# A change to a kernel

A Trainium2 kernel in Tile for eight cores. Each change is traced through the code before it is run; then its result is given, and at the end why.

## The inputs

From the reference program:

~~~python
kernel_name = 'mk_decoder_preln_d1_seqx_r8_fc4bb7'
~~~

The reference program's inputs, by name, type and shape, before any split over the cores:

~~~text
x: bfloat16 [32, 128, 128]
ctx_1024: bfloat16 [32, 77, 128]
L0_attn_Wq: bfloat16 [128, 128]
L0_attn_bq: bfloat16 [128]
L0_attn_Wk: bfloat16 [128, 128]
L0_attn_bk: bfloat16 [128]
L0_attn_Wv: bfloat16 [128, 128]
L0_attn_bv: bfloat16 [128]
L0_attn_Wo: bfloat16 [128, 128]
L0_attn_bo: bfloat16 [128]
L0_attn_m: bfloat16 [16]
L0_xattn_fm_w: bfloat16 [8, 8]
L0_xattn_fm_b: bfloat16 [8]
L0_xattn_fc_w: bfloat16 [128, 256]
L0_xattn_fc_b: bfloat16 [128]
L0_ffn_router_w: bfloat16 [16, 128]
L0_ffn_gate_up_proj: bfloat16 [16, 128, 256]
L0_ffn_down_proj: bfloat16 [16, 128, 128]
L0_ffn_shared_gate_w: bfloat16 [512, 128]
L0_ffn_shared_up_w: bfloat16 [512, 128]
L0_ffn_shared_down_w: bfloat16 [128, 512]
~~~

## The kernel

This version passes the check below. Lines that stand in the diff are not repeated here, as marked.

~~~python
from concourse import mybir
import concourse.bass as bass
AF = mybir.ActivationFunctionType
ALU = mybir.AluOpType
DT = mybir.dt
AX = mybir.AxisListType
F32, F16, BF16 = DT.float32, DT.float16, DT.bfloat16
B, T, D, H, K = 4, 128, 128, 16, 77
# ... lines 9 to 14 stand in the diff
def fv(ap, dims, off=0):
    return bass.AP(ap.tensor, ap.offset + off, [ap.ap[0]] + [list(d) for d in dims])
def kernel(tc, ins, outs):
    nc = tc.nc
    ins = {k: v[:] for k, v in ins.items()}
    x, ctxi = ins["x"], ins["ctx_1024"]
    V, S, P, G = nc.vector, nc.scalar, nc.tensor, nc.gpsimd
    out = outs[0][:]
    with tc.sbuf_pool(name="cst", bufs=1) as cp, tc.sbuf_pool(name="wk", bufs=1) as wp, \
            tc.psum_pool(name="ps", bufs=1) as ps:
        def ct(shape, dt, name):
            return cp.tile(shape, dt, name=name)
# ... lines 27 to 33 stand in the diff
        brow = ct([1, 3 * D], BF16, "brow")
        cx = ct([K, B, D], BF16, "cx")
        fmw = ct([8, 8], BF16, "fmw")
        fmb = ct([1, 8], BF16, "fmb")
        mrow = ct([1, H], BF16, "mrow")
        wo = ct([128, D], BF16, "wo")
        bo = ct([1, D], BF16, "bo")
        fcb = ct([1, D], BF16, "fcb")
        fcw = ct([128, 256], BF16, "fcw")
        rwt = ct([16, D], BF16, "rwt")
        sgw = ct([128, 4, D], BF16, "sgw")
        suw = ct([128, 4, D], BF16, "suw")
        sdw = ct([128, 4 * D], BF16, "sdw")
        wgu = ct([128, 16, 256], BF16, "wgu")
        wdn = ct([128, 16, 128], BF16, "wdn")
        dma = nc.sync.dma_start
        xr = x.rearrange("b t f -> t b f")
        dma(out=xt[0][:], in_=xr[:, 0:2, :])
        dma(out=xt[1][:], in_=xr[:, 2:4, :])
        for i, n in enumerate(("q", "k", "v")):
            nc.scalar.dma_start(out=wqkv[:, i * D:(i + 1) * D], in_=ins[f"L0_attn_W{n}"])
        for i, n in enumerate(("q", "k", "v")):
            dma(out=brow[:, i * D:(i + 1) * D], in_=ins[f"L0_attn_b{n}"].unsqueeze(0))
        dma(out=fmw[:], in_=ins["L0_xattn_fm_w"])
        dma(out=fmb[:], in_=ins["L0_xattn_fm_b"].unsqueeze(0))
        dma(out=mrow[:], in_=ins["L0_attn_m"].unsqueeze(0))
        dma(out=wo[:], in_=ins["L0_attn_Wo"])
        dma(out=cx[:], in_=ctxi.rearrange("b t f -> t b f"))
        dma(out=bo[:], in_=ins["L0_attn_bo"].unsqueeze(0))
        dma(out=fcb[:], in_=ins["L0_xattn_fc_b"].unsqueeze(0))
        dma(out=fcw[:], in_=ins["L0_xattn_fc_w"])
        dma(out=rwt[:], in_=ins["L0_ffn_router_w"])
        dma(out=sgw[:], in_=ins["L0_ffn_shared_gate_w"].rearrange("(c p) h -> p c h", p=128))
        dma(out=suw[:], in_=ins["L0_ffn_shared_up_w"].rearrange("(c p) h -> p c h", p=128))
# ... lines 68 to 77 stand in the diff
        idh = ct([128, 128], F16, "idh")
        V.tensor_copy(idh[:], identf[:])
# ... lines 80 to 127 stand in the diff
            nm = ct([1, H], F32, "nm")
            V.tensor_scalar(nm[:], mrow[:], -1.0, None, ALU.mult)
            am = ct([1, H], F32, "am")
            V.tensor_tensor(am[:], nm[:], mrow[:], ALU.min)
            S.activation(em[:], am[:], AF.Exp)
            e1 = ct([1, H], F32, "e1")
            V.tensor_scalar(e1[:], em[:], 1.0, None, ALU.add)
            r1 = ct([1, H], F32, "r1")
            V.reciprocal(r1[:], e1[:])
            pos = ct([1, H], F32, "pos")
            V.tensor_scalar(pos[:], mrow[:], 0.0, None, ALU.is_ge)
            om = ct([1, H], F32, "om")
            V.tensor_tensor(om[:], pos[:], em[:], ALU.max)
            sg = ct([1, H], F32, "sgm")
            V.tensor_tensor(sg[:], om[:], r1[:], ALU.mult)
            sm3 = ct([1, H], F32, "sm3")
            S.activation(sm3[:], sg[:], AF.Exp, scale=-lnn)
            scp = pm()
            P.matmul(scp[:, :H], ones32[0:1, :], sm3[:], start=True, stop=True)
            hs8 = ct([128, H], F32, "hs8")
            V.tensor_tensor(hs8[:], scp[:, :H], hm8[:], ALU.mult)
            V.tensor_copy(maskS[:], fv(hs8[:], [(1, 16), (0, 8)]))
        def prep_fm():
            fwp = pm((128, 1024), BF16)
            P.transpose(fwp[:8, :8], fmw[:], idb[:8, :8])
            fwT = ct([8, 16], BF16, "fwT")
            V.tensor_copy(fwT[:, 0:8], fwp[:8, :8])
            V.tensor_scalar(fwT[:, 8:16], fwp[:8, :8], -1.0, None, ALU.mult)
            rep = ct([8, 128], BF16, "rep")
            G.tensor_copy(fv(rep[:], [(8, 16), (1, 8)]), fv(idb[:8, :8], [(0, 16), (1, 8)]))
            brf = ct([1, 16], F32, "brf")
            G.tensor_copy(brf[:, 0:8], fmb[:])
            G.tensor_scalar(brf[:, 8:16], fmb[:], -1.0, None, ALU.mult)
            G.tensor_copy(browf[:], fv(brf[:], [(0, 16), (1, 16)]))
            wfp = pm()
            P.matmul(wfp[:, :16], rep[:], fwT[:], start=True, stop=True)
            wfs = ct([128, 16], F32, "wfs")
            V.tensor_copy(wfs[:], wfp[:, :16])
            V.tensor_tensor(wf[:], fv(wfs[:], [(0, 16), (1, 16)]), fv(hm8[:], [(1, 16), (0, 16)]), ALU.mult)
            bcp = pm()
            P.matmul(bcp[:, :1], browf[:, 0:8, :].rearrange("p h e -> p (h e)"), onesr[:, 0:1], start=True, stop=True)
            V.tensor_scalar(bcol[:], bcp[:, :1], -SH, None, ALU.add)
        def prep_cxT():
            tp = pa((128, 1024), BF16)
            for b in range(B):
                P.transpose(tp[:, b * 78:b * 78 + 77], cx[:, b, :], idb[:K, :K])
            V.tensor_copy(cxT[:], fv(tp[:], [(78, 4), (1, 77)]))
        def prep_k(g):
# ... lines 176 to 185 stand in the diff
                     skip_group_check=True)
            for j in range(2):
                b = b2 * 2 + j
                P.matmul(vp[:K, j * 256:(j + 1) * 256], cxT[:, b, :], wf2, start=False, stop=(j == 1),
                         skip_group_check=True)
            S.activation(vf[b2][:, :, :, 0:16], vp[:K, :].rearrange("p (b h e) -> p b h e", b=2, h=16),
                         AF.Exp, bias=mSH[:K, :])
        def prep_fcT():
            tp = pa((128, 1024), BF16)
            for c in range(2):
                P.transpose(tp[:, c * 128:(c + 1) * 128], fcw[:, c * 128:(c + 1) * 128], idb[:])
            P.transpose(tp[:, 256:272], rwt[:], idb[:16, :16])
            V.tensor_copy(fcT[:].rearrange("p c f -> p (c f)"), tp[:, 0:256])
            V.tensor_copy(rw[:], tp[:, 256:272])
        def prep_sw(k):
            src, dst, sc = ((sgw[:].rearrange("p c h -> p (c h)"), sgT, 1.0),
                            (suw[:].rearrange("p c h -> p (c h)"), suT, 1.0), (sdw[:], sdT, 1.0))[k]
            tp = pa((128, 1024), BF16)
            for c in range(4):
                P.transpose(tp[:, c * 128:(c + 1) * 128], src[:, c * 128:(c + 1) * 128], idb[:])
            S.activation(dst[:].rearrange("p c f -> p (c f)"), tp[:, 0:512], AF.Copy, scale=sc)
        R = [ps.tile([128, 2, D], F32, name=f"R{h}", bufs=1)[:] for h in range(2)]
        def ln_stats(src, name):
            st = wt([128, 2, 6], F32, name + "st")
            mv = wt([128, 2, 2], F32, name + "mv")
            for j in range(2):
                V.bn_stats(st[:, j, :], src[:, j, :])
            for j in range(2):
                V.bn_aggr(mv[:, j, :], st[:, j, :])
            return mv
        def rs_pool(mv, name):
            ve = wt([128, 2], F32, name + "lv")
            V.tensor_scalar(ve[:], mv[:, :, 1], 1e-5, None, ALU.add)
            rs = wt([128, 2], F32, name + "rs")
            G.tensor_tensor(rs[:], ve[:], nh[:, :2], ALU.pow)
            return rs
        def ln_norm(src, mv, rs, name):
            xn = wt([128, 2, D], F16, name + "xn")
            for j in range(2):
                V.tensor_scalar(xn[:, j, :], src[:, j, :], mv[:, j, 0:1], rs[:, j:j + 1], ALU.subtract, ALU.mult)
            return xn
        def tposed(src, name, eng=None):
            tp = pa((128, 1024), F16)
            for j in range(2):
                P.transpose(tp[:, j * 128:(j + 1) * 128], src[:, j, :], idh[:])
            o = wt([128, 256], F16, name)
            (eng or S.copy)(o[:], tp[:, :256])
# ... lines 233 to 263 stand in the diff
            for st in range(2):
                t1 = wt([128, 64], F32, f"nt1{st}")
                V.scalar_tensor_tensor(t1[:], n2c[:], -0.5, rn, ALU.mult, ALU.mult)
                t2 = wt([128, 64], F32, f"nt2{st}")
                V.tensor_tensor(t2[:], t1[:], rn, ALU.mult)
                r2 = wt([128, 64], F32, f"nr{st}")
# ... lines 270 to 367 stand in the diff
        def xfc(b):
            oh = ohs[b]
            ot = pa((128, 1024), F16)
            for g in range(2):
                P.transpose(ot[:, g * 128:(g + 1) * 128], oh[:, g * 8:(g + 1) * 8, :].rearrange("p h e -> p (h e)"),
                            idh[:])
            oT = wt([128, 256], F16, "oT")
            S.activation(oT[:], ot[:, :256], AF.Copy)
# ... lines 376 to 388 stand in the diff
                         skip_group_check=True)
            lgv = lg[:, :32].rearrange("p (b e) -> p b e", e=16)
            mx = wt([128, 2], F32, "mx")
            V.tensor_reduce(mx[:], lgv, AX.X, ALU.max)
            th = wt([128, 2], F32, "th")
            S.activation(th[:], mx[:], AF.Tanh, scale=0.5)
            oh1 = wt([128, 2, 16], F32, "oh1")
            V.tensor_tensor(oh1[:], lgv, fv(mx[:], [(1, 2), (0, 16)]), ALU.is_equal)
            ei = wt([128, 2, 16], F32, "ei")
            V.tensor_tensor(ei[:], oh1[:], fv(io[:], [(0, 2), (1, 16)]), ALU.mult)
            es = wt([128, 2], F16, "es")
            V.tensor_reduce(es[:], ei[:], AX.X, ALU.max)
            scr = wt([128, 2], F32, "scr")
            V.tensor_scalar(scr[:], th[:], 0.5, 0.5, ALU.mult, ALU.add)
# ... lines 403 to 474 stand in the diff
            with tc.collective(replica_groups=[list(range(8))], shared_outs=[every[:]], sems=1) as cc:
                (recv,) = cc.sems
                cc.remote_dma_broadcast_einops(every[:].rearrange("p r b f -> p r (b f)"),
                                               y[:].rearrange("p b f -> p (b f)"), remote_sem=recv,
                                               repeat="R p f -> S p R f")
                cc.wait_inc(recv, 16, acquire=[every[:]])
# ... lines 481 to 519 stand in the diff
~~~

## The check

Each version is built for the chip and then run in the instruction-level simulator with its race detector on. The run must end, and the outputs must be finite and agree with the reference within bounds. A version can fail by a data race, a semaphore race, a deadlock, NaN or inf, wrong values, a read of memory that it has not written, or a refusal by the build. The simulator fills memory that was never written with NaN and refuses most reads of bytes that still belong to an earlier tile. Tile gives a tile its slot at its first write; tiles of one tag take their slots in the order in which the code first writes them, while other ready work may be reordered; a deadlock over slots is found when the kernel is built.

## Change 1, to the kernel above

~~~diff
--- before.py
+++ after.py
@@ -9,6 +9,7 @@
 SHIFT_LN2 = 6
 SH = SHIFT_LN2 * 0.6931471805599453
 SSCALE = 2.0 ** (2 * SHIFT_LN2) / 128.0 ** 0.5
+OFFSET = 70.0
 def input_shard_spec():
     ax = ("core_a", "core_b", "hbm")
     return {"x": (ax, None, None), "ctx_1024": (ax, None, None)}
@@ -27,7 +28,9 @@
         def wt(shape, dt, name, bufs=2):
             return wp.tile(shape, dt, name=name, bufs=bufs)
         def pa(shape=(128, 512), dt=F32):
-            return ps.tile(list(shape), dt, name="pa", bufs=6, tag="pa")
+            return ps.tile(list(shape), dt, name="pa", bufs=2, tag="pa")
+        def pp():
+            return ps.tile([128, 2, 512], F32, name="pp", bufs=2, tag="pp")
         pm = pa
         xt = [ct([128, 2, D], BF16, f"xt{h}") for h in range(2)]
         wqkv = ct([128, 3 * D], BF16, "wqkv")
@@ -68,10 +71,16 @@
         dma(out=sdw[:], in_=ins["L0_ffn_shared_down_w"])
         dma(out=wgu[:], in_=ins["L0_ffn_gate_up_proj"].rearrange("e h f -> h e f"))
         dma(out=wdn[:], in_=ins["L0_ffn_down_proj"].rearrange("e f h -> f e h"))
+        ones32 = ct([128, 128], F32, "ones32")
+        V.memset(ones32[:], 1.0)
         onesr = ct([1, 128], BF16, "onesr")
         V.memset(onesr[:], 1.0)
-        ones32 = ct([128, 128], F32, "ones32")
-        V.memset(ones32[:], 1.0)
+        nh = ct([128, 4], F32, "nh")
+        V.memset(nh[:], -0.5)
+        offc = ct([128, 1], F32, "offc")
+        V.memset(offc[:], OFFSET)
+        warm = ct([128, 1], F32, "warm")
+        S.activation(warm[:], nh[:, 0:1], AF.Exp)
         identf = ct([128, 128], F32, "identf")
         G.affine_select(out=identf[:], in_=ones32[:], compare_op=ALU.is_equal, fill=0.0, base=0,
                         pattern=[[-1, 128]], channel_multiplier=1)
@@ -80,48 +89,38 @@
         idb = ct([128, 128], BF16, "idb")
         V.tensor_copy(idb[:], identf[:])
         hm8 = ct([128, H], F32, "hm8")
-        G.affine_select(out=hm8[:], in_=ones32[:, :H], compare_op=ALU.is_ge, fill=0.0, base=0,
-                        pattern=[[-8, H]], channel_multiplier=1)
-        G.affine_select(out=hm8[:], in_=hm8[:], compare_op=ALU.is_ge, fill=0.0, base=7,
-                        pattern=[[8, H]], channel_multiplier=-1)
         par = ct([128, 2], F32, "par")
         par8 = ct([128, 2, 4], F32, "par8")
-        for pr in range(2):
-            G.affine_select(out=par8[:, pr, :], in_=ones32[:, :4], compare_op=ALU.is_ge, fill=0.0,
-                            base=-16 * pr, pattern=[[-32, 4]], channel_multiplier=1)
-            G.affine_select(out=par8[:, pr, :], in_=par8[:, pr, :], compare_op=ALU.is_ge, fill=0.0,
-                            base=16 * pr + 15, pattern=[[32, 4]], channel_multiplier=-1)
-        sel4 = ct([128, 4, 4], F32, "sel4")
-        G.affine_select(out=sel4[:], in_=fv(ones32[:], [(4, 4), (1, 4)]), compare_op=ALU.is_equal, fill=0.0, base=0,
-                        pattern=[[-1, 4], [-32, 4]], channel_multiplier=1)
-        nh = ct([128, 4], F32, "nh")
-        V.memset(nh[:], -0.5)
         io = ct([128, 16], F32, "io")
-        G.iota(io[:], pattern=[[-1, 16]], base=16, channel_multiplier=0, allow_small_or_imprecise_dtypes=True)
-        negm = [ct([128, 4, 32], F16, f"negm{j}") for j in range(4)]
-        for j in range(4):
-            G.memset(negm[j][:].rearrange("p i s -> p (i s)"), 0.0)
         mSH = ct([128, 1], F32, "mSH")
-        G.memset(mSH[:], -SH)
         vf = [ct([K, 2, H, 17], F16, f"vf{h}") for h in range(2)]
-        for h in range(2):
-            G.memset(vf[h][:].rearrange("p b h e -> p (b h e)"), 2.0 ** -SHIFT_LN2)
         wf = ct([128, H, 16], BF16, "wf")
         wf2 = wf[:].rearrange("p h e -> p (h e)")
         bcol = ct([128, 1], F32, "bcol")
         browf = ct([1, 16, 16], BF16, "browf")
         maskS = ct([128, H, 8], F32, "maskS")
+        kf = [ct([128, B, K], F16, f"kf{g}") for g in range(2)]
         kblk = [ct([128, B, 2, K], F16, f"kb{g}") for g in range(2)]
-        sel = ct([128, 4, K], F16, "sel")
-        sels = ct([128, 4], F32, "sels")
         cxT = ct([128, B, K], BF16, "cxT")
         fcT = ct([128, 2, D], BF16, "fcT")
         rw = ct([128, 16], BF16, "rw")
         sgT, suT, sdT = [ct([128, 4, D], BF16, n) for n in ("sgT", "suT", "sdT")]
+        def prep_pool():
+            G.affine_select(out=hm8[:], in_=ones32[:, :H], compare_op=ALU.is_ge, fill=0.0, base=0,
+                            pattern=[[-8, H]], channel_multiplier=1)
+            G.affine_select(out=hm8[:], in_=hm8[:], compare_op=ALU.is_ge, fill=0.0, base=7,
+                            pattern=[[8, H]], channel_multiplier=-1)
+            for pr in range(2):
+                G.affine_select(out=par8[:, pr, :], in_=ones32[:, :4], compare_op=ALU.is_ge, fill=0.0,
+                                base=-16 * pr, pattern=[[-32, 4]], channel_multiplier=1)
+                G.affine_select(out=par8[:, pr, :], in_=par8[:, pr, :], compare_op=ALU.is_ge, fill=0.0,
+                                base=16 * pr + 15, pattern=[[32, 4]], channel_multiplier=-1)
+            G.memset(mSH[:], -SH)
+            for h in range(2):
+                G.memset(vf[h][:].rearrange("p b h e -> p (b h e)"), 2.0 ** -SHIFT_LN2)
+            G.iota(io[:], pattern=[[-1, 16]], base=16, channel_multiplier=0, allow_small_or_imprecise_dtypes=True)
         def prep_par():
             V.tensor_reduce(par[:], par8[:], AX.X, ALU.add)
-            V.tensor_reduce(sels[:], sel4[:], AX.X, ALU.add)
-            V.tensor_copy(sel[:], fv(sels[:], [(1, 4), (0, K)]))
         def prep_scale():
             lnn = 4.852030263919617
             em = ct([1, H], F32, "em")
@@ -176,10 +175,14 @@
             kp = pa()
             P.matmul(kp[:, :B * K], wf2[:, g * 128:(g + 1) * 128], cxT[:].rearrange("p b k -> p (b k)"),
                      start=True, stop=True)
-            kf = ct([128, B, K], F16, f"kf{g}")
-            S.activation(kf[:].rearrange("p b k -> p (b k)"), kp[:, :B * K], AF.Exp, bias=bcol[:])
+            S.activation(kf[g][:].rearrange("p b k -> p (b k)"), kp[:, :B * K], AF.Exp, bias=bcol[:])
+        def prep_kd(g):
+            km = ct([128, B], F16, f"km{g}")
+            V.tensor_reduce(km[:], kf[g][:], AX.X, ALU.max)
+            kd = ct([128, B, K], F16, f"kd{g}")
+            V.tensor_tensor(kd[:], kf[g][:], fv(km[:], [(1, B), (0, K)]), ALU.subtract)
             for pr in range(2):
-                V.tensor_scalar(kblk[g][:, :, pr, :], kf[:], par[:, pr:pr + 1], None, ALU.mult)
+                V.tensor_scalar(kblk[g][:, :, pr, :], kd[:], par[:, pr:pr + 1], None, ALU.mult)
         def prep_v(b2):
             vp = pa()
             P.matmul(vp[:K, :], onesr[:, :K], fv(browf[:], [(0, 2), (1, 256)]), start=True, stop=False,
@@ -233,31 +236,32 @@
             return o
         def act_copy(o, i, scale=1.0):
             S.activation(o, i, AF.Copy, scale=scale)
-        qks = [None, None]
+        qks, qTs, mms = {}, {}, {}
         def qk_bias(h):
-            qks[h] = [pa() for _ in range(2)]
-            for j in range(2):
-                P.matmul(qks[h][j][:, 0:384], onesr[:], brow[:], start=True, stop=False, skip_group_check=True)
-        def attn(h):
+            qks[h] = pp()
+            for j in range(2):
+                P.matmul(qks[h][:, j, 0:384], onesr[:], brow[:], start=True, stop=False, skip_group_check=True)
+        def at_norm(h):
             mv = ln_stats(xt[h], "l1")
-            rs = rs_pool(mv, "l1")
-            yield
-            xn = ln_norm(xt[h], mv, rs, "l1")
-            xnT = tposed(xn, "xnT", act_copy)
-            yield
+            return mv, rs_pool(mv, "l1")
+        def at_T(h, st):
+            xn = ln_norm(xt[h], st[0], st[1], "l1")
+            return tposed(xn, "xnT", act_copy)
+        n2s, vvs, qkhs = {}, {}, {}
+        def at_qkv(h, xnT):
             qk = qks[h]
+            for j in range(2):
+                P.matmul(qk[:, j, 0:384], xnT[:, j * 128:(j + 1) * 128], wqkv[:], start=False, stop=True,
+                         skip_group_check=True)
             sq = wt([128, 2, 256], F32, "sq")
-            vv = wt([128, 2, D], F16, "vv")
+            S.activation(sq[:], qk[:, :, 0:256], AF.Square)
+            n2s[h] = sq
+        def at_nrm(h):
+            sq = n2s[h]
             n2 = wt([128, 64], F32, "n2")
-            for j in range(2):
-                P.matmul(qk[j][:, 0:384], xnT[:, j * 128:(j + 1) * 128], wqkv[:], start=False, stop=True,
-                         skip_group_check=True)
-                S.activation(sq[:, j, :], qk[j][:, 0:256], AF.Square)
-                V.tensor_reduce(n2[:, 32 * j:32 * j + 32], sq[:, j, :].rearrange("p (h d) -> p h d", d=8), AX.X,
-                                ALU.add)
+            V.tensor_reduce(n2[:], sq[:].rearrange("p b (h d) -> p (b h) d", d=8), AX.X, ALU.add)
             n2c = wt([128, 64], F32, "n2c")
             V.tensor_scalar(n2c[:], n2[:], 1e-24, None, ALU.max)
-            yield
             yi = wt([128, 64], DT.int32, "yi")
             V.tensor_scalar(yi[:], n2c[:].bitcast(DT.int32), -0.5, 1597463007.0, ALU.mult, ALU.add)
             rn = yi[:].bitcast(F32)
@@ -270,98 +274,102 @@
                 V.scalar_tensor_tensor(r2[:], t2[:], 1.5, rn, ALU.add, ALU.mult)
                 rn = r2[:]
             qkh = wt([128, 2, 32, 8], F16, "qkh")
-            for j in range(2):
-                V.tensor_tensor(qkh[:, j, :, :], fv(qk[j][:], [(8, 32), (1, 8)]),
-                                fv(rn, [(1, 32), (0, 8)], off=32 * j), ALU.mult)
-                S.activation(vv[:, j, :], qk[j][:, 256:384], AF.Copy)
-            yield
-            qkf = qkh[:].rearrange("p b h d -> p b (h d)")
+            V.tensor_tensor(qkh[:], fv(qks[h][:], [(512, 2), (8, 32), (1, 8)]), fv(rn, [(32, 2), (1, 32), (0, 8)]),
+                            ALU.mult)
+            qkhs[h] = qkh
+        def at_vv(h):
+            vv = wt([128, 2, D], F16, "vv")
+            S.activation(vv[:], qks[h][:, :, 256:384], AF.Copy)
+            vvs[h] = vv
+        def at_S(h):
+            qkf = qkhs[h][:].rearrange("p b h d -> p b (h d)")
             stp = pa()
             for j in range(2):
-                P.matmul(stp[:, j * 128:(j + 1) * 128], vv[:, j, :], qkf[:, j, 128:256], start=True, stop=True)
-            qT = tposed(qkf[:, :, 0:128], "qT", act_copy)
+                P.matmul(stp[:, j * 128:(j + 1) * 128], vvs[h][:, j, :], qkf[:, j, 128:256], start=True, stop=True)
             stm = wt([128, 2, D], F16, "stm")
             V.tensor_tensor(stm[:], stp[:, :256].rearrange("p (b f) -> p b f", b=2), fv(maskS[:], [(0, 2), (1, 128)]),
                             ALU.mult)
-            yield
+            tp = pa((128, 1024), F16)
+            for j in range(2):
+                P.transpose(tp[:, j * 128:(j + 1) * 128], qkf[:, j, 0:128], idh[:])
+            qTs[h] = ct([128, 256], F16, f"qT{h}")
+            S.activation(qTs[h][:], tp[:, :256], AF.Copy)
+            return stm
+        def at_M(h, stm):
             mp = pa()
             for j in range(2):
                 P.matmul(mp[:, j * 128:(j + 1) * 128], stm[:, j, :], wo[:], start=True, stop=True)
-            mm = wt([128, 2, D], F16, "mm")
-            S.activation(mm[:].rearrange("p b f -> p (b f)"), mp[:, :256], AF.Copy)
-            for j in range(2):
-                P.matmul(R[h][:, j, :], qT[:, j * 128:(j + 1) * 128], mm[:, j, :], start=False, stop=True,
+            mms[h] = ct([128, 2, D], F16, f"mm{h}")
+            S.activation(mms[h][:].rearrange("p b f -> p (b f)"), mp[:, :256], AF.Copy)
+        def x_bo(dst, h):
+            P.matmul(dst, idb[:], xt[h][:], start=True, stop=False, skip_group_check=True)
+            P.matmul(dst, onesr[:], fv(bo[:], [(0, 2), (1, D)]), start=False, stop=False, skip_group_check=True)
+        def attn_add(dst, h):
+            for j in range(2):
+                P.matmul(dst[:, j, :], qTs[h][:, j * 128:(j + 1) * 128], mms[h][:, j, :], start=False, stop=True,
                          skip_group_check=True)
-            yield
-        def r_init():
-            for h in range(2):
-                P.matmul(R[h], idb[:], xt[h][:], start=True, stop=False, skip_group_check=True)
-                P.matmul(R[h], onesr[:], fv(bo[:], [(0, 2), (1, D)]), start=False, stop=False, skip_group_check=True)
-        qf = [None, None]
-        def ln2a(h):
-            mv = ln_stats(R[h], "l2")
-            rs = rs_pool(mv, "l2")
-            x1n = ln_norm(R[h], mv, rs, "l2")
+        def x_fcb(h):
             P.matmul(R[h], onesr[:], fv(fcb[:], [(0, 2), (1, D)]), start=False, stop=False, skip_group_check=True)
+        qf = {}
+        x1 = {}
+        def x1_init(h):
+            x1[h] = pp()[:, 0, 0:256].rearrange("p (b f) -> p b f", b=2)
+            x_bo(x1[h], h)
+        def x1_add(h):
+            attn_add(x1[h], h)
+        def ln2_a(h):
+            mv = ln_stats(x1[h], "l2")
+            return mv, rs_pool(mv, "l2")
+        def ln2_b(h, st):
+            x1n = ln_norm(x1[h], st[0], st[1], "l2")
             x1T = tposed(x1n, "x1T", act_copy)
             qp = pa()
             for g in range(2):
-                P.matmul(qp[:, g * 256:(g + 1) * 256], wf2[:, g * 128:(g + 1) * 128], x1T[:], start=True, stop=True)
+                P.matmul(qp[:, g * 256:(g + 1) * 256], wf2[:, g * 128:(g + 1) * 128], x1T[:], start=True, stop=True,
+                         skip_group_check=True)
             qf[h] = wt([128, 2, 256], F16, "qf")
             S.activation(qf[h][:].rearrange("p g t -> p (g t)"), qp[:], AF.Exp, bias=bcol[:])
-        mTs = {}
-        def xmax(b):
+        pts, ovs, ohs, dcs = {}, {}, {}, {}
+        def scores(b, pi, kk, shift=None):
             q = qf[b // 2]
             t0 = (b % 2) * 128
-            for pi in range(2):
-                at = [pa() for _ in range(2)]
-                for g in range(2):
-                    for ii in range(2):
-                        i = 2 * pi + ii
-                        P.matmul(at[ii][:, g * 154:(g + 1) * 154], q[32 * i:32 * i + 32, g, t0:t0 + 128],
-                                 kblk[g][32 * i:32 * i + 32, b, :, :].rearrange("p r k -> p (r k)"),
-                                 start=True, stop=True, skip_group_check=True)
-                for ii in range(2):
-                    i = 2 * pi + ii
-                    V.tensor_reduce(negm[b][:, i, 0:4], at[ii][:, :308].rearrange("p (s k) -> p s k", k=K),
-                                    AX.X, ALU.max, negate=True)
-        def xmT(b):
-            tp = pa((128, 1024), F16)
-            P.transpose(tp[:, :128], negm[b][:].rearrange("p i s -> p (i s)"), idh[:])
-            mT = wt([128, 128], F16, "mT")
-            V.tensor_copy(mT[:], tp[:, :128])
-            mTs[b] = mT
-        pts = {}
-        def xscore(b, pi):
-            q = qf[b // 2]
-            t0 = (b % 2) * 128
-            pts[b, pi] = wt([K, 8, 128], BF16, "pt", 4)
-            sc = [pa(), pa()]
+            sc = pp()
             for s in range(4):
                 g, pr = divmod(s, 2)
                 for ii in range(2):
                     i = 2 * pi + ii
-                    P.matmul(sc[ii][:K, s * 128:(s + 1) * 128], kblk[g][32 * i:32 * i + 32, b, pr, :],
-                             q[32 * i:32 * i + 32, g, t0:t0 + 128], start=(s == 0), stop=False, skip_group_check=True)
-            for s in range(4):
-                for ii in range(2):
-                    i = 2 * pi + ii
-                    P.matmul(sc[ii][:K, s * 128:(s + 1) * 128], sel[32 * i:32 * i + 32, s, :],
-                             mTs[b][32 * i:32 * i + 32, :], start=False, stop=True, skip_group_check=True)
-            for ii in range(2):
-                i = 2 * pi + ii
-                S.activation(pts[b, pi][:, 4 * ii:4 * ii + 4, :].rearrange("p s t -> p (s t)"), sc[ii][:K, :], AF.Exp,
-                             scale=SSCALE)
-        ohs = {}
-        def xpv(b):
-            ov = pa()
-            for i in range(4):
+                    P.matmul(sc[:K, ii, s * 128:(s + 1) * 128], kk[g][32 * i:32 * i + 32, b, pr, :],
+                             q[32 * i:32 * i + 32, g, t0:t0 + 128], start=(s == 0), stop=(shift is None),
+                             skip_group_check=True)
+            if shift is not None:
+                for s in range(4):
+                    for ii in range(2):
+                        P.matmul(sc[:K, ii, s * 128:(s + 1) * 128], fv(shift[:], [(0, K)], off=4 * (2 * pi + ii) + s),
+                                 idh[:], start=False, stop=True, skip_group_check=True)
+            pts[b, pi] = wt([K, 8, 128], BF16, "pt", 4)
+            if shift is None:
+                S.activation(pts[b, pi][:].rearrange("p s t -> p (s t)"), sc[:K, :, :].rearrange("p i c -> p (i c)"),
+                             AF.Exp, scale=SSCALE, bias=offc[:K, :])
+            else:
+                S.activation(pts[b, pi][:].rearrange("p s t -> p (s t)"), sc[:K, :, :].rearrange("p i c -> p (i c)"),
+                             AF.Exp, scale=SSCALE)
+        def xpv(b, pi):
+            if pi == 0:
+                ovs[b] = pa()
+            ov = ovs[b]
+            for i in (2 * pi, 2 * pi + 1):
                 for s in range(4):
                     h = 8 * (s // 2) + 2 * i + s % 2
-                    P.matmul(ov[:, h * 17:(h + 1) * 17], pts[b, i // 2][:, 4 * (i % 2) + s, :], vf[b // 2][:, b % 2, h, :],
+                    P.matmul(ov[:, h * 17:(h + 1) * 17], pts[b, pi][:, 4 * (i % 2) + s, :], vf[b // 2][:, b % 2, h, :],
                              start=True, stop=True, skip_group_check=True)
+        def xnorm(b):
+            ov = ovs[b]
+            if b % 2 == 0:
+                dcs[b // 2] = wt([128, 2, 16], F32, "dc")
+            dc = dcs[b // 2][:, b % 2, :]
+            V.tensor_scalar(dc, fv(ov[:], [(17, 16)], off=16), 1e-36, None, ALU.max)
             rc = wt([128, 16], F32, "rc")
-            V.reciprocal(rc[:], fv(ov[:], [(17, 16)], off=16))
+            V.reciprocal(rc[:], dc)
             oh = wt([128, 16, 16], F16, "oh")
             V.tensor_tensor(oh[:], fv(ov[:], [(17, 16), (1, 16)]), fv(rc[:], [(1, 16), (0, 16)]), ALU.mult)
             ohs[b] = oh
@@ -376,13 +384,53 @@
             for g in range(2):
                 P.matmul(R[b // 2][:, b % 2, :], oT[:, g * 128:(g + 1) * 128], fcT[:, g, :], start=False, stop=True,
                          skip_group_check=True)
-        PE_POOL = (3, 7, 11, 15)
-        def ffn(h, late):
+        def check(h):
+            dm = wt([128, 1], F32, "dm")
+            V.tensor_reduce(dm[:], dcs[h][:].rearrange("p b e -> p (b e)"), AX.X, ALU.min)
+            vi = wt([128, 1], F32, "vi")
+            V.tensor_scalar(vi[:], dm[:], 1e-34, None, ALU.is_lt)
+            cp_ = pa()
+            P.matmul(cp_[:1, 0:1], vi[:], ones32[:, 0:1], start=True, stop=True)
+            fl = wt([1, 1], DT.int32, "fl")
+            V.tensor_copy(fl[:], cp_[:1, 0:1])
+            return fl
+        def redo(h, fl):
+            cnt = nc.values_load(fl[0:1, 0:1], engines=(mybir.EngineType.PE, mybir.EngineType.Activation,
+                                                        mybir.EngineType.DVE), min_val=0, max_val=128)
+            with tc.If(cnt > 0):
+                x_bo(R[h], h)
+                attn_add(R[h], h)
+                x_fcb(h)
+                kt = [wt([128, B, 2, K], F16, f"kt{g}", 1) for g in range(2)]
+                for g in range(2):
+                    for pr in range(2):
+                        V.tensor_scalar(kt[g][:, :, pr, :], kf[g][:], par[:, pr:pr + 1], None, ALU.mult)
+                for b in (2 * h, 2 * h + 1):
+                    q = qf[h]
+                    t0 = (b % 2) * 128
+                    negm = wt([128, 16], F16, "negm", 1)
+                    for i in range(4):
+                        at = pa()
+                        for g in range(2):
+                            P.matmul(at[:, g * 154:(g + 1) * 154], q[32 * i:32 * i + 32, g, t0:t0 + 128],
+                                     kt[g][32 * i:32 * i + 32, b, :, :].rearrange("p r k -> p (r k)"),
+                                     start=True, stop=True, skip_group_check=True)
+                        V.tensor_reduce(negm[:, 4 * i:4 * i + 4], at[:, :308].rearrange("p (s k) -> p s k", k=K),
+                                        AX.X, ALU.max, negate=True)
+                    for pi in range(2):
+                        scores(b, pi, kt, negm)
+                        xpv(b, pi)
+                    xnorm(b)
+                    xfc(b)
+        F = [{}, {}]
+        def f_ln(h):
             mv = ln_stats(R[h], "l3")
-            rs = rs_pool(mv, "l3")
-            hn = ln_norm(R[h], mv, rs, "l3")
-            hT = tposed(hn, "hT", act_copy)
-            yield
+            F[h]["st"] = (mv, rs_pool(mv, "l3"))
+        def f_T(h):
+            F[h]["hn"] = ln_norm(R[h], *F[h]["st"], "l3")
+            F[h]["hT"] = tposed(F[h]["hn"], "hT", act_copy)
+        def f_route(h):
+            hT, hn = F[h]["hT"], F[h]["hn"]
             lg = pa()
             for j in range(2):
                 P.matmul(lg[:, j * 16:(j + 1) * 16], hT[:, j * 128:(j + 1) * 128], rw[:], start=True, stop=True,
@@ -403,72 +451,68 @@
             hs = wt([128, 2, D], F16, "hs")
             for j in range(2):
                 V.tensor_scalar(hs[:, j, :], hn[:, j, :], scr[:, j:j + 1], None, ALU.mult)
-            yield
             ep = pa()
             for j in range(2):
                 P.matmul(ep[:, j * 128:(j + 1) * 128], fv(es[:], [(0, 128)], off=j), idh[:], start=True, stop=True,
                          skip_group_check=True)
             eb = wt([128, 256], F16, "eb")
             S.activation(eb[:], ep[:, :256], AF.Copy)
-            hsT = tposed(hs, "hsT", act_copy)
-            yield
-            def glu(g, u, n, name):
-                hh = wt([128, n], BF16, name)
-                if late:
-                    sl = wt([128, n], BF16, name + "s")
-                    S.activation(sl[:], g, AF.Silu)
-                    V.tensor_tensor(hh[:], sl[:], u, ALU.mult)
-                else:
-                    t = wt([128, n], BF16, name + "t")
-                    S.activation(t[:], g, AF.Tanh, scale=0.5)
-                    a = wt([128, n], BF16, name + "a")
-                    V.scalar_tensor_tensor(a[:], t[:], 1.0, g, ALU.add, ALU.mult)
-                    V.scalar_tensor_tensor(hh[:], a[:], 0.5, u, ALU.mult, ALU.mult)
-                return hh
-            mk = [(wt([128, 3, 256], F16, f"mk{q}"), wt([128, 256], F16, f"mp{q}")) for q in range(4)]
-            gu = pa()
-            def masked(q, src, dt, name):
-                m3, m1 = mk[q]
-                x3, x1 = wt([128, 3, 256], dt, name + "3"), wt([128, 256], dt, name + "1")
-                G.tensor_tensor(x1[:], m1[:], src[:], ALU.mult)
-                V.tensor_tensor(x3[:], m3[:], fv(src[:], [(0, 3), (1, 256)]), ALU.mult)
-                return [x3[:, k, :] for k in range(3)] + [x1[:]]
-            def masks(q):
-                V.tensor_scalar(mk[q][1][:], eb[:], float(13 - 4 * q), None, ALU.is_equal)
-                for k in range(3):
-                    V.tensor_scalar(mk[q][0][:, k, :], eb[:], float(16 - 4 * q - k), None, ALU.is_equal)
-            def routed(q):
-                xe = masked(q, hsT, F16, "xe")
-                for k in range(4):
-                    e = 4 * q + k
-                    for j in range(2):
-                        P.matmul(gu[:, j * 256:(j + 1) * 256], wgu[:, e, j * 128:(j + 1) * 128], xe[k],
-                                 start=(e == 0 and j == 0), stop=(e == 15), skip_group_check=True)
-            def shared(c):
-                sg = pa()
+            F[h]["eb"] = eb
+            F[h]["hsT"] = tposed(hs, "hsT", act_copy)
+            F[h]["mk"] = [(wt([128, 3, 256], F16, f"mk{q}"), wt([128, 256], F16, f"mp{q}")) for q in range(4)]
+        def f_mask(h, q):
+            m3, m1 = F[h]["mk"][q]
+            eb = F[h]["eb"]
+            V.tensor_scalar(m1[:], eb[:], float(13 - 4 * q), None, ALU.is_equal)
+            for k in range(3):
+                V.tensor_scalar(m3[:, k, :], eb[:], float(16 - 4 * q - k), None, ALU.is_equal)
+        def masked(h, q, src, dt, name):
+            m3, m1 = F[h]["mk"][q]
+            x3, x1_ = wt([128, 3, 256], dt, name + "3"), wt([128, 256], dt, name + "1")
+            G.tensor_tensor(x1_[:], m1[:], src[:], ALU.mult)
+            V.tensor_tensor(x3[:], m3[:], fv(src[:], [(0, 3), (1, 256)]), ALU.mult)
+            return [x3[:, k, :] for k in range(3)] + [x1_[:]]
+        def f_gu(h):
+            F[h]["gu"] = pp()[:, 0, :]
+        def f_xe(h, q):
+            xe = masked(h, q, F[h]["hsT"], F16, "xe")
+            gu = F[h]["gu"]
+            for k in range(4):
+                e = 4 * q + k
+                for j in range(2):
+                    P.matmul(gu[:, j * 256:(j + 1) * 256], wgu[:, e, j * 128:(j + 1) * 128], xe[k],
+                             start=(e == 0 and j == 0), stop=(e == 15), skip_group_check=True)
+        def glu(g, u, shape, name):
+            sl, uc, hh = [wt(shape, BF16, name + t) for t in "suh"]
+            S.activation(sl[:], g, AF.Silu)
+            S.activation(uc[:], u, AF.Copy)
+            V.tensor_tensor(hh[:], sl[:], uc[:], ALU.mult)
+            return hh
+        def f_sh(h, cc):
+            hT = F[h]["hT"]
+            sg = pp()
+            for c in range(2):
                 for j, w in ((0, sgT), (1, suT)):
-                    P.matmul(sg[:, j * 256:(j + 1) * 256], w[:, c, :], hT[:], start=True, stop=True,
+                    P.matmul(sg[:, c, j * 256:(j + 1) * 256], w[:, 2 * cc + c, :], hT[:], start=True, stop=True,
                              skip_group_check=True)
-                hh = glu(sg[:, 0:256], sg[:, 256:512], 256, "shh")
+            F[h]["sh", cc] = glu(sg[:, :, 0:256], sg[:, :, 256:512], [128, 2, 256], "sh")
+        def f_shd(h, cc):
+            hh = F[h]["sh", cc]
+            for c in range(2):
                 for j in range(2):
-                    P.matmul(R[h][:, j, :], hh[:, j * 128:(j + 1) * 128], sdT[:, c, :], start=False, stop=False,
-                             skip_group_check=True)
-            for q in range(4):
-                masks(q)
-                routed(q)
-                yield
-                shared(q)
-                yield
-            rh = glu(gu[:, 0:256], gu[:, 256:512], 256, "rhh")
-            yield
-            for q in range(4):
-                he = masked(q, rh, BF16, "he")
-                for k in range(4):
-                    e = 4 * q + k
-                    for j in range(2):
-                        P.matmul(R[h][:, j, :], he[k][:, j * 128:(j + 1) * 128], wdn[:, e, :], start=False,
-                                 stop=(e == 15), skip_group_check=True)
-                yield
+                    P.matmul(R[h][:, j, :], hh[:, c, j * 128:(j + 1) * 128], sdT[:, 2 * cc + c, :], start=False,
+                             stop=False, skip_group_check=True)
+        def f_glu(h):
+            gu = F[h]["gu"]
+            F[h]["rh"] = glu(gu[:, 0:256], gu[:, 256:512], [128, 256], "rh")
+        def f_he(h, q):
+            he = masked(h, q, F[h]["rh"], BF16, "he")
+            for k in range(4):
+                e = 4 * q + k
+                for j in range(2):
+                    P.matmul(R[h][:, j, :], he[k][:, j * 128:(j + 1) * 128], wdn[:, e, :], start=False,
+                             stop=(e == 15), skip_group_check=True)
+        def f_out(h):
             y = wt([128, 2, D], BF16, "y")
             S.activation(y[:], R[h], AF.Copy)
             every = ct([128, 8, 2, D], BF16, f"every{h}")
@@ -481,39 +525,117 @@
             ov_ = out.rearrange("(r b) t f -> t r b f", r=8)
             for j in range(2):
                 nc.sync.dma_start(out=ov_[:, :, 2 * h + j, :], in_=every[:, :, j, :])
-            yield
-        def n(g, k=1):
-            for _ in range(k):
-                next(g, None)
-        qk_bias(0)
-        qk_bias(1)
-        a0, a1 = attn(0), attn(1)
-        for k in range(3):
-            n(a0)
-            n(a1)
-        prep_scale()
-        r_init()
-        n(a0, 9)
-        n(a1, 9)
-        prep_fm()
-        prep_par()
-        prep_cxT()
-        ln2a(0)
-        prep_k(0)
-        prep_k(1)
-        ln2a(1)
-        for b in range(4):
-            xmax(b)
-            xmT(b)
-            xscore(b, 0)
-            xscore(b, 1)
-            if b == 0:
-                prep_v(0)
-                prep_v(1)
-                prep_fcT()
-            xpv(b)
-            xfc(b)
-        for k in range(3):
-            prep_sw(k)
-        n(ffn(0, False), 50)
-        n(ffn(1, True), 50)
+        ET = mybir.EngineType
+        with tc.manual_schedule(engines={ET.PE, ET.Activation, ET.DVE}):
+            qk_bias(0)
+            qk_bias(1)
+            s0 = at_norm(0)
+            s1 = at_norm(1)
+            prep_pool()
+            T0 = at_T(0, s0)
+            at_qkv(0, T0)
+            T1 = at_T(1, s1)
+            at_qkv(1, T1)
+            at_vv(0)
+            at_vv(1)
+            prep_fm()
+            prep_scale()
+            at_nrm(0)
+            prep_cxT()
+            at_nrm(1)
+            st0 = at_S(0)
+            prep_par()
+            at_M(0, st0)
+            st1 = at_S(1)
+            x1_init(0)
+            x1_add(0)
+            m0 = ln2_a(0)
+            at_M(1, st1)
+            x1_init(1)
+            x1_add(1)
+            prep_k(0)
+            prep_k(1)
+            prep_kd(0)
+            ln2_b(0, m0)
+            m1 = ln2_a(1)
+            prep_kd(1)
+            for h in range(2):
+                x_bo(R[h], h)
+                attn_add(R[h], h)
+                x_fcb(h)
+            scores(0, 0, kblk)
+            scores(0, 1, kblk)
+            ln2_b(1, m1)
+            prep_v(0)
+            scores(1, 0, kblk)
+            xpv(0, 0)
+            prep_fcT()
+            scores(1, 1, kblk)
+            xpv(0, 1)
+            xnorm(0)
+            prep_v(1)
+            scores(2, 0, kblk)
+            xpv(1, 0)
+            xfc(0)
+            scores(2, 1, kblk)
+            xpv(1, 1)
+            xnorm(1)
+            fl0 = check(0)
+            scores(3, 0, kblk)
+            xfc(1)
+            xpv(2, 0)
+            scores(3, 1, kblk)
+            xpv(2, 1)
+            xnorm(2)
+            redo(0, fl0)
+            f_ln(0)
+            xfc(2)
+            xpv(3, 0)
+            xpv(3, 1)
+            xnorm(3)
+            fl1 = check(1)
+            f_T(0)
+            xfc(3)
+            f_route(0)
+            for k in range(3):
+                prep_sw(k)
+            redo(1, fl1)
+            f_ln(1)
+            f_gu(0)
+            f_mask(0, 0)
+            f_xe(0, 0)
+            f_sh(0, 0)
+            f_T(1)
+            f_mask(0, 1)
+            f_xe(0, 1)
+            f_route(1)
+            f_mask(0, 2)
+            f_shd(0, 0)
+            f_xe(0, 2)
+            f_sh(0, 1)
+            f_mask(0, 3)
+            f_xe(0, 3)
+            f_shd(0, 1)
+            f_glu(0)
+            f_gu(1)
+            f_mask(1, 0)
+            f_xe(1, 0)
+            f_he(0, 0)
+            f_he(0, 1)
+            f_sh(1, 0)
+            f_mask(1, 1)
+            f_xe(1, 1)
+            f_shd(1, 0)
+            f_he(0, 2)
+            f_he(0, 3)
+            f_out(0)
+            f_mask(1, 2)
+            f_xe(1, 2)
+            f_sh(1, 1)
+            f_mask(1, 3)
+            f_xe(1, 3)
+            f_shd(1, 1)
+            f_glu(1)
+            for q in range(4):
+                f_he(1, q)
+            f_out(1)
~~~

### Trace

1. The diff in order.
   - `OFFSET`, `offc`, `nh` and `warm` are added. `pa` drops from 6 slots to 2, and tag `pp` gets 2 slots of [128,2,512] F32.
   - The Pool setup moves into `prep_pool`. `negm`, `sel4`, `sel` and `sels` go, and `kf` is hoisted.
   - `prep_k` splits off `prep_kd`, which subtracts a per-feature maximum.
   - The attention generator is cut into `at_*` functions on `pp` tiles. `qT{h}` and `mm{h}` become constants.
   - `x1` gets a PSUM tile of its own, and R is built later.
   - `xmax`, `xmT` and `xscore` become `scores`. `xpv` splits by `pi`, with `xnorm` after it.
   - `check` and `redo` add a `tc.If`. `ffn` is cut into `f_*` functions.
   - PE, Activation and DVE get a manual order.

2. PSUM space. `pa` is 2 x 1 bank, since (128,1024) BF16 is also 2 KiB. `pp` is 2 x 4 KiB, or 4 banks. R0 and R1 hold 1 KiB each, padded to one bank, so 2. That is 2+4+2 = 8 of 8 banks, an exact fit.

3. Can the `pp` slots deadlock under the fixed order? First writes run qk0, qk1, x1[0], x1[1], sc(0,0), sc(0,1), and so on.
   - x1[0] needs a qk tile freed. `at_vv` and `at_nrm` for both halves precede `x1_init(0)`, so it gets one.
   - sc(0,0) needs x1[0], last read in `ln2_b(0, m0)`, which is earlier.
   - sc(0,1) is written before `ln2_b(1, m1)`, which still reads x1[1]. However, sc(0,0) is freed by its own Exp, and the slot comes from the free pool. Even if it waited for x1[1], the last reader there is `ln_norm` on DVE, and nothing ahead of that on DVE needs sc(0,1). No cycle.

4. `pp` in the second half. `gu` of half 0 is first written in `f_xe(0, 0)` and held until `f_glu(0)`. Between them `f_sh(0, 0)` and `f_sh(0, 1)` each take a tile. The first is freed by its Silu and Copy, both on ScalarE and both before the second, so the two pass through the one remaining slot. `gu(1)` is first written after `f_glu(0)`. This closes given allocation from free slots.

5. `pa` with two slots. The long holders are `ovs[b]`, from `xpv(b,0)` to `xnorm(b)`.
   - b=0: only `prep_fcT` takes the other slot.
   - b=1: `xfc(0)` takes it. b=2: nothing does.
   - b=3: `xnorm(3)` comes before `check(1)`.
   - Entering `redo(0)`, ov2 has been released by `xnorm(2)`.
   - `prep_fm` uses fwp, wfp, bcp in turn, each read on DVE before the third is written. `at_S` uses stp then tp, both with readers ahead of the next request.
   Never more than one is held across another request.

6. Work tiles across `redo(0)`. pt has 4 slots: pt(3,0) and pt(3,1) are live, and two are free after `xpv(2,1)`. Inside, each `scores` is followed by its `xpv`, so two suffice. `oh` has 2 slots: oh2 is live and oh1 was freed by `xfc(1)`. Inside, `xnorm` and `xfc` alternate on the free one. `dc`: `check(0)` freed dc0 while dc1 is live. `ohs[2]` is not rebound. Closed.

7. Two-bank reads. `S.activation(pts[b, pi]..., sc[:K, :, :]...)` reads 1024 contiguous F32 over two banks. The Trainium skill's advanced details page says one instruction may read several PSUM banks. Output index 4*ii+s matches the index in `xpv`, `4 * (i % 2) + s`. In `at_nrm`, `fv(qks[h][:], [(512, 2), (8, 32), (1, 8)])` covers columns 0..255 of each bank, and `rn` as [(32,2),(1,32),(0,8)] walks 64 norms. Shapes agree with [128,2,32,8].

8. Accumulation bits. In `scores`, each bank ii gets start at s=0; s=1..3 find cleared bits in their columns and overwrite. For the moved bias, `qks[h][:, j, 0:384]` has one start per bank. x1 begins with `x_bo` start=True over its 256 columns. In `redo`, `x_bo(R[h], h)` starts R again, so everything is rebuilt: residual, attention, fc bias, then both `xfc`. `f_ln(0)` follows `redo(0)`, and `xfc(1)` precedes it.

9. Row tiles in one bank. The Trainium skill's PSUM page warns that writes from different row tiles into one bank collide. Bank ii of `sc` is written only from row group i = 2*pi+ii, and the `at` tile in `redo` only from group i. The shift matmuls use all rows on the same bank, yet only inside the conditional. That is a residual doubt, limited to a taken branch.

10. Is the new softmax equal? kd = kf - km, with km a maximum over k per feature and batch; q·km is constant over k, so the softmax is unchanged. q is positive, so scores are at most 0 and pt at most e^70, about 2.5e30. Sums over 77 remain far below F32 and BF16 limits. The denominator is clamped at 1e-36, so its reciprocal is at most 1e36, finite. Underflow below 1e-34 is counted by `check` and redone with exact maxima. `check(0)` follows `xnorm(1)`, so both halves of dc are written; `check(1)` follows `xnorm(3)`.

11. New operands and first writers. `offc` and `nh` are memset by DVE before use. `fl` is written from a [1,1] matmul as int32 before `values_load`. `hm8`, `par8`, `mSH`, `vf` and `io` are written in `prep_pool` before `prep_fm`, `prep_par`, `prep_v` and `f_route`. `negm` [128,16] is written whole, 4 columns per i. No Pool instruction touches PSUM: `masked` on G reads SBUF `m1` and `src`. The body of `redo` uses only PE, Activation and DVE, the three engines given the register.

12. The feed-forward cut. `f_sh(h, cc)` covers chunks 2*cc+c, 0..3, and `f_shd` adds all four to R. `shh` has two slots: sh(1,0) comes after `f_shd(0, 0)` and `f_shd(0, 1)`. `rhh` for half 0 lives until `f_he(0, 3)`, with the second slot for half 1. All `f_he(0, q)` precede `f_out(0)`. Silu times the copy equals the earlier tanh form.

13. Weighing. No certain fault was found. The riskiest access is sc(0,1) taking a `pp` slot while x1[1] is live; it is closed by the Exp that ends `scores(0, 0, kblk)` and by the `ln_norm` on DVE being independent of it. The conditional inside the manual order is the remaining doubt. The forecast is a pass.

Verdict before the run: it passes the check (chance of passing: 77 in 100).

### Result

The version deadlocked.

~~~text
concourse.bass_interp.DeadlockException: Deadlock detected!
Tile pt_703 (needed by I-657, BassTileConditionalBlock from kernel.py::400) is waiting for a slot of tag 'pt' (without tag= or offset=, a tile's tag is its name) of pool 'wk' (bufs=4); only 2 of that tag's slots are held (by pt_602, pt_629), but this control-flow block can't start until as many are free as its body uses.
If the tiles on a line above must be live at the same time, raise bufs= for their tag or give some of them another tag.
Core 0, ins I-840, InstBNStats from kernel.py::215 deadlocked waiting for instruction I-753, InstMatmult from kernel.py::385 to complete in instruction I-840
Core 0, ins I-840, InstBNStats from kernel.py::215 deadlocked waiting for instruction I-662, InstMatmult from kernel.py::312 to complete in instruction I-840
Core 0, ins I-840, InstBNStats from kernel.py::215 deadlocked waiting for instruction I-837, InstMatmult from kernel.py::385 to complete in instruction I-840
Core 0, ins I-840, InstBNStats from kernel.py::215 deadlocked waiting for instruction I-657, BassTileConditionalBlock from kernel.py::400 to start in instruction I-840
Core 0, ins I-841, InstBNStats from kernel.py::215 deadlocked waiting for instruction I-662, InstMatmult from kernel.py::312 to complete in instruction I-841
Core 0, ins I-841, InstBNStats from kernel.py::215 deadlocked waiting for instruction I-840, InstBNStats from kernel.py::215 to start in instruction I-841
Core 0, ins I-842, InstBNStatsAggregate from kernel.py::217 deadlocked waiting for instruction I-840, InstBNStats from kernel.py::215 to complete in instruction I-842
Core 0, ins I-842, InstBNStatsAggregate from kernel.py::217 deadlocked waiting for instruction I-841, InstBNStats from kernel.py::215 to start in instruction I-842
Core 0, ins I-843, InstBNStatsAggregate from kernel.py::217 deadlocked waiting for instruction I-841, Inst
~~~

## Trying a fix

The message says block I-657 needs tile pt_703, while 2 of the 4 `pt` slots are held and the block cannot start until its body's full number is free. In `redo(0)` the body calls `scores` for two b and two pi: 4 `pt` tiles. The two held are pt(3,0) and pt(3,1), whose readers `xpv(3, 0)` and `xpv(3, 1)` stand after `redo(0, fl0)` in PE's fixed order: a cycle. The new `redo` call set it off; step 6 counted reuse inside the body. Tag `oh` has the same slip: the body makes 2, there are 2 slots, and oh2 waits for `xfc(2)` after the block. The message is cut before naming it. The repair must supply 4+2 `pt` and 2+1 `oh` slots; adding them keeps the new order, where moving `redo(0, fl0)` would not.

~~~diff
--- before.py
+++ after.py
@@ -347,5 +347,5 @@
                         P.matmul(sc[:K, ii, s * 128:(s + 1) * 128], fv(shift[:], [(0, K)], off=4 * (2 * pi + ii) + s),
                                  idh[:], start=False, stop=True, skip_group_check=True)
-            pts[b, pi] = wt([K, 8, 128], BF16, "pt", 4)
+            pts[b, pi] = wt([K, 8, 128], BF16, "pt", 6)
             if shift is None:
                 S.activation(pts[b, pi][:].rearrange("p s t -> p (s t)"), sc[:K, :, :].rearrange("p i c -> p (i c)"),
@@ -371,5 +371,5 @@
             rc = wt([128, 16], F32, "rc")
             V.reciprocal(rc[:], dc)
-            oh = wt([128, 16, 16], F16, "oh")
+            oh = wt([128, 16, 16], F16, "oh", 3)
             V.tensor_tensor(oh[:], fv(ov[:], [(17, 16), (1, 16)]), fv(rc[:], [(1, 16), (0, 16)]), ALU.mult)
             ohs[b] = oh
~~~

With two `pt` and one `oh` held, 4 and 2 remain free, as the body needs. For `pa`, `pp`, `rc` and `oT` nothing is held at `redo(0, fl0)`; `dc` needs one and dc0 is free. At `redo(1, fl1)` all are free. SBUF grows by 4 KiB plus 512 bytes per partition, which is small. What remains is a fault hidden by the build failure, in the conditional inside the manual order or in the new softmax values, so a pass is likely but not certain. Chance of passing: 77 in 100.

The patched version passed the check.

The run confirms that 6 `pt` slots and 3 `oh` slots let the build finish and the outputs agree; it was not run on a chip. The patch cures the fault, keeps the order, and gives up only SBUF space. The `oh` line was not tested alone. "The repair must supply 4+2" is too strong: separate tags for the body would serve. "Before naming it" is a guess, since the printed message names only `pt`. The row tiles of step 9 stay open in a taken branch.

## Why change 1 failed

The message gives the rule: a control-flow block starts only when, for each tag whose tiles its body itself first writes, such as `pt`, as many slots are free as its body uses. Tiles that the body itself frees do not lower that number to the two that step 6 allowed.

The starting kernel also had a 4-slot `pt`, but no conditional and no fixed order, so nothing needed several of its slots free together.

On a chip. The build stops while the instructions are being ordered, so no program exists and nothing reaches a chip.

The trace in hindsight. Step 6 went wrong: "pt(3,0) and pt(3,1) are live, and two are free", "so two suffice". Its count of free slots was right. It then assumed that this reuse inside the body lowers what the block needs, as in straight-line code, whereas a Tile conditional is scheduled as one discrete unit and can't start until as many slots are free as its body uses. The printed order showed the rest.

The same step's line on `oh`, "alternate on the free one", rests on the same assumption. By the message's rule that tag would also block; no run raised `pt` alone, so this was not shown.

Step 13 called the conditional a remaining doubt, but ranked a `pp` access above it. Step 1 has a slip without effect: it lists `nh` as added, while the diff only moves it. The patched version keeps the `scores` lines that step 9 doubted, and its pass does not show whether the branch was taken.

To carry over. For each tag that the body of a `tc.If` uses, take the tag's slots and subtract those of tiles that the body does not use and that are held at the block and freed only by an instruction after it. What is left must be at least the number of slots that the body uses, those that its own tiles already hold included. Tiles may stay held across the block, as two of the six `pt` slots do in the patched version. Under a fixed engine order, the order of the calls shows which tiles these are.
